# Masked graph attention layer followed by a top-two mixture-of-experts feed-forward layer

A Trainium2 kernel in raw Bass, and a series of changes to it. Each change is traced through the code, then its result is given.

The attention phase works through 32 groups of four tiles: SP loads, turns and stores rows, PE multiplies into PSUM, and ACT, DVE and Pool evacuate, normalise and split values into fp16 high and low parts. The router phase ranks the second choices, and the shared phase runs one expert over all rows while pair rows are scattered into `slots_dram`. The routed phase then processes 80 units, 56 of 512 rows and 24 of 256. For each, SP loads transposed rows and pair numbers, PE computes `hidden` and `output`, ACT applies Gelu, DVE writes low parts and `y_sb`, and Pool scatters the result to `pairs_dram`. Counting semaphores order the engines, and `combine_phase` adds the weighted pairs to `x_res`.

## The inputs

The reference program's inputs, by name, type and shape:

~~~text
x: float32 [128, 128, 128]
adj: float32 [128, 128, 128]
L0_gnn_Wq: float32 [128, 128]
L0_gnn_bq: float32 [128]
L0_gnn_Wk: float32 [128, 128]
L0_gnn_bk: float32 [128]
L0_gnn_Wv: float32 [128, 128]
L0_gnn_bv: float32 [128]
L0_gnn_Wo: float32 [128, 128]
L0_gnn_bo: float32 [128]
L0_ffn_Wr: float32 [128, 8]
L0_ffn_W1s: float32 [128, 512]
L0_ffn_b1s: float32 [512]
L0_ffn_W2s: float32 [512, 128]
L0_ffn_b2s: float32 [128]
L0_ffn_W1p: float32 [8, 128, 512]
L0_ffn_b1p: float32 [8, 512]
L0_ffn_W2p: float32 [8, 512, 128]
L0_ffn_b2p: float32 [8, 128]
~~~

## The kernel

This version passes the check below. Parts that the changes do not touch are left out, as marked.

~~~python
from contextlib import ExitStack
import concourse.bass as bass
from concourse import mybir
ALU = mybir.AluOpType
ACT = mybir.ActivationFunctionType
AX_X = mybir.AxisListType.X
F32 = mybir.dt.float32
U32 = mybir.dt.uint32
I32 = mybir.dt.int32
F16 = mybir.dt.float16
BF16 = mybir.dt.bfloat16
P = 128
NT = 128
GT = 4
NG = NT // GT
H = 8
HD = 16
VW = 2 * HD
HH = H // 2
NEG = -9000000000000000.0
EPS = 1e-5
E = 8
EA = E + 1
FC = 4
F = FC * P
TOP = 2
SHARED = E
UT = GT * P
WHOLE = TOP * NT * P // UT - E
HALF = UT // 2
NU = WHOLE + (TOP * NT * P - WHOLE * UT) // HALF + E
ROW = P + 2
REGION = NT * P + UT
assert REGION % P == 0 and (E - 1) * REGION // P + NT <= 2048
BLANK = E * REGION
SENT = NG - 3
KEPT = NG
SCALE_COLS = (NT + 1) * E
XS = 64.0
WS = 64.0
HS = 16.0
def attention_phase(nc, ctx, d, x_res, x_rows, row_words, logits, rt, row_sent, xT_dram, slots_dram):
    def sb(name, shape, dt=F32):
        return ctx.enter_context(nc.sbuf_tensor(name, shape, dt))
    def ps(name, shape, dt=F32):
        return ctx.enter_context(nc.psum_tensor(name, shape, dt))
    def sem(name):
        return ctx.enter_context(nc.semaphore(name))
    ident = sb("ident", [P, P])
    ident16 = sb("ident16", [P, P], F16)
# ... lines 51 to 71 left out
    QT = sb("QT", [P, 2, GT * P])
    KT = sb("KT", [P, 2, 2, GT * P])
    V = sb("V", [P, 2, GT, H, VW])
# ... lines 75 to 94 left out
    S = ps("S", [P, 4, 512])
    PT = ps("PT", [P, HH, P])
    OD = ps("OD", [P, 512])
    ON = ps("ON", [P, 512])
    M0 = ps("M0", [P, 512])
    S_heads = S[:, :, 0:2 * P].rearrange("p r (e k) -> p r e k", e=2)
    RANK = ON[:, H * VW:H * VW + GT * E].rearrange("p (j e) -> p j e", e=E)
# ... lines 102 to 112 left out
    s = {n: sem(n) for n in names}
    def wait(eng, name, count):
        if not (isinstance(count, int) and count <= 0):
            eng.wait_ge(s[name], count)
    def set_up(eng, g):
        if not isinstance(g, int):
            eng.wait_ge(prep, 4)
    LAST_ROWS = {NG - 2: xnT, NG - 1: QT[:, 1]}
    def rows16(g):
        if isinstance(g, int) and g in LAST_ROWS:
            return LAST_ROWS[g][:, :].bitcast(F16).rearrange("p (j a c) -> p j a c", j=GT, a=2)
        return x16[:]
    def has(g, off=0, n=NG):
        return not isinstance(g, int) or 0 <= g - off < n
    M0_ORDER = [("aT", 2, "aT_sb"), ("out", 2, "x2_done"), ("xT", -1, "xT_sb"),
                ("Q", -1, "q_sb"), ("K", -1, "k_sb"), ("V", -1, "v_sb"), ("lg", 3, "lg_sb")]
    LAST = {(NG - 2, "aT"): S[:, 0], (NG - 2, "out"): S[:, 1], (NG - 1, "aT"): S[:, 2], (NG - 1, "out"): S[:, 3]}
    def last_bank(g, task):
        return LAST.get((g, task), M0) if isinstance(g, int) else M0
# ... lines 132 to 146 left out
    last_turned = {NG - 2: sem("last_turned0"), NG - 1: sem("last_turned1")}
    def rows_turned(eng, g):
        if isinstance(g, int) and g in last_turned:
            eng.wait_ge(last_turned[g], GT * 16)
        else:
            wait(eng, "x2T_in", (g + 1) * GT * 16)
    NCONST = 13
    distance = probs[:, :, :, :].rearrange("p b h k -> p (b h k)").bitcast(I32)[:, 0:SCALE_COLS]
# ... lines 155 to 157 left out
    def _(sp):
# ... lines 159 to 166 left out
        def load_x(g, q):
            if not isinstance(g, int) or g >= 2:
                sp.wait_ge(x_loaded[q], g // 2 * 16 if isinstance(g, int) else (g - q) * 8)
            sp.dma_start(x_res[:, bass.ds(g * GT, GT), :],
                         d["x"][bass.ds(g * GT, GT)].rearrange("b t c -> t b c")).then_inc(x_loaded[q], 16)
        def load_adj(g, q):
            wait(sp, "mask_ready", g - 1)
            sp.dma_start(adj[:, q], d["adj"][bass.ds(g * GT, GT)].rearrange("b t c -> t b c")).then_inc(adj_loaded[q], 16)
        def store_xT(g, q):
            rows_turned(sp, g)
            sp.dma_start(xT_dram[bass.ds(g, 1)].rearrange("o p a t -> p o a t"),
                         xT[:, q].unsqueeze(1)).then_inc(xT_stored[q], 16)
        def keep_rows(g):
            wait(sp, "split_done", g + 1)
            sp.dma_start(x_rows[:, bass.ds(g * GT, GT), 0:2 * P], rows16(g).rearrange("p j a c -> p j (a c)"))\
                .then_inc(s["rows_kept"], 16)
        def turn_rows(g, q):
            done = last_turned[g] if isinstance(g, int) and g in last_turned else s["x2T_in"]
            for j in range(GT):
                sp.dma_start_transpose(xT[:, q, :, j * P:(j + 1) * P], rows16(g)[:, j].rearrange("p a c -> p (a c)"))\
                    .then_inc(done, 16)
# ... lines 188 to 198 left out
        with sp.Fori(3, NG // 2 - 1) as r:
# ... lines 200 to 207 left out
            keep_rows(2 * r - 4)
            turn_rows(2 * r - 4, 0)
        load_adj(NG - 2, 0)
        store_xT(NG - 8, 0)
        keep_rows(NG - 7)
        turn_rows(NG - 7, 1)
        load_adj(NG - 1, 1)
        store_xT(NG - 7, 1)
        keep_rows(NG - 6)
        turn_rows(NG - 6, 0)
        for g in range(NG - 6, NG - 2):
            if g + 1 == NG - 2:
                keep_rows(g + 1)
                store_xT(g, g % 2)
                turn_rows(g + 1, (g + 1) % 2)
            else:
                store_xT(g, g % 2)
                keep_rows(g + 1)
                turn_rows(g + 1, (g + 1) % 2)
        keep_rows(NG - 1)
        turn_rows(NG - 1, 1)
        store_xT(NG - 2, 0)
        store_xT(NG - 1, 1)
        sp.wait_ge(s["rows_kept"], 16 * NG)
        sp.wait_ge(xT_stored[0], 16 * NG // 2)
        sp.wait_ge(xT_stored[1], 16 * NG // 2)
    def pair_blocks(eng, step):
        step(-1, 1)
        step(0, 0)
# ... lines 237 to 245 left out
    def _(pool):
# ... lines 247 to 253 left out
        def norm1(g, q):
# ... lines 255 to 261 left out
            pool.tensor_tensor(xn[:], xg, mv1[:, q, :, 0:1].to_broadcast([P, GT, P]),
                               ALU.subtract).then_inc(s["xc1_done"], 1)
            wait(pool, "rs1_done", g + 1)
            wait(pool, "xc1_done", g + 1)
# ... lines 266 to 273 left out
        def split(g):
# ... lines 275 to 279 left out
            pool.tensor_tensor(xc2[:], x_res[:, bass.ds(g * GT, GT), :], mv2[:, :, 0:1].to_broadcast([P, GT, P]),
                               ALU.subtract).then_inc(s["xc2_done"], 1)
            wait(pool, "rs2_done", g + 1)
            wait(pool, "xc2_done", g + 1)
# ... lines 284 to 296 left out
            wait(pool, "xs2_done", g + 1)
            pool.tensor_copy(rows[:, :, 0], xc2[:]).then_inc(s["hi_done"], 1)
            wait(pool, "hi_done", g + 1)
            pool.tensor_tensor(rows[:, :, 1], xc2[:], rows[:, :, 0], ALU.subtract).then_inc(s["split_done"], 1)
        def mask(g, q):
            pool.wait_ge(adj_loaded[q], (g // 2 + 1) * 16)
            wait(pool, "s_ps", (g - 1) * GT)
            pool.tensor_scalar(negmask[:, q], adj[:, q], 0.0, NEG, ALU.is_le, ALU.mult).then_inc(s["mask_ready"], 1)
        def scatter(g, j, paced=None):
            if paced is not None and paced < NT:
                wait(pool, "s_ps", paced + 1)
            wait(pool, "slot_ready", g + 1)
            wait(pool, "rows_kept", 16 * (g + 1))
            if g:
                pool.wait_ge(row_sent[j], 16 * g)
            pool.indirect_dma_start(slots_dram, bass.IndirectOffsetOnAxis(ap=rt.pair_slot[:, g * GT + j, 0:1], axis=0),
                                    row_words[:, g * GT + j, :], None).then_inc(row_sent[j], 16)
# ... lines 314 to 338 left out
    def _(dve):
# ... lines 340 to 347 left out
        dve.wait_ge(prep, 9)
        dve.tensor_tensor(wr16[:, 1], wr64[:], wr16[:, 0], ALU.subtract).then_inc(prep, 1)
        dve.wait_ge(ids_set, 1)
        dve.tensor_scalar(phase, distance, E - 1, None, ALU.bitwise_and).then_inc(scan_steps, 1)
# ... lines 352 to 363 left out
        def stats1(g, q):
            set_up(dve, g)
            dve.wait_ge(x_loaded[q], (g // 2 + 1) * 16 if isinstance(g, int) else (g - q) * 8 + 16)
            wait(dve, "xn_ready", g - 1)
            wait(dve, "aggr1", g)
            for j in range(GT):
                last = dve.bn_stats(bn1[:, j, :], x_res[:, g * GT + j, :])
            last.then_inc(s["bn1_done"], 1)
        def gather1(g, q):
            wait(dve, "bn1_done", g + 1)
            if not isinstance(g, int):
                dve.memset(turn[:], 0.0)
            for j in range(GT):
                last = dve.bn_aggr(mv1[:, q, j, :], bn1[:, j, :])
            last.then_inc(s["aggr1"], 1)
        def keep_K(g, q):
            wait(dve, "k_ps", g + 1)
            dve.tensor_scalar(KT[:, q, 0], M0[:, :], parity[:, 0:1], kb[:, 0:1], ALU.mult, ALU.add).then_inc(s["k_even"], 1)
        def residual(g, bank=M0):
            wait(dve, "out_ps", g + 1)
            wait(dve, "bias_added", g + 1)
            xg = x_res[:, bass.ds(g * GT, GT), :]
            dve.tensor_tensor(xg, bank[:, :].rearrange("p (j c) -> p j c", j=GT), xg, ALU.add).then_inc(s["x2_done"], 1)
        def stats2(g):
            set_up(dve, g)
            wait(dve, "x2_done", g + 1)
            wait(dve, "aggr2", g)
            for j in range(GT):
                last = dve.bn_stats(bn2[:, j, :], x_res[:, g * GT + j, :])
            last.then_inc(s["bn2_done"], 1)
        def gather2(g):
            set_up(dve, g)
            wait(dve, "bn2_done", g + 1)
            wait(dve, "xs2_done", g)
            for j in range(GT):
                last = dve.bn_aggr(mv2[:, j, :], bn2[:, j, :])
            last.then_inc(s["aggr2"], 1)
# ... lines 401 to 409 left out
        def softmax_shift(t, b):
            wait(dve, "s_ps", t + 1)
            wait(dve, "sub_done", t)
            dve.tensor_reduce(smax[:].rearrange("p (r e) -> p r e", e=2), S_heads, AX_X, ALU.max).then_inc(s["max_done"], 1)
            wait(dve, "max_done", t + 1)
            wait(dve, "pt_ps", 2 * (t - 1))
            dve.tensor_tensor(probs[:, b].rearrange("p (r e) k -> p r e k", e=2), S_heads,
                              smax[:].rearrange("p (r e) -> p r e", e=2).unsqueeze(3).to_broadcast([P, 4, 2, P]),
                              ALU.subtract).then_inc(s["sub_done"], 1)
        def choose(g, q):
            set_up(dve, g)
# ... lines 421 to 496 left out
    def _(act):
        act.wait_ge(prep, 8)
        def evac(task, g, q):
            if task == "xT":
                wait(act, "xT_ps", g + 1)
                act.activation(xnT[:], M0[:, :], ACT.Copy).then_inc(s["xT_sb"], 1)
            elif task == "Q":
                wait(act, "q_ps", g + 1)
                act.activation(QT[:, q], M0[:, :], ACT.Identity, bias=qb[:], scale=0.25).then_inc(s["q_sb"], 1)
            elif task == "K":
                wait(act, "k_ps", g + 1)
                wait(act, "k_even", g + 1)
                act.activation(KT[:, q, 1], M0[:, :], ACT.Identity, bias=kb[:, 1:2],
                               scale=parity[:, 1:2]).then_inc(s["k_sb"], 1)
            elif task == "V":
                wait(act, "v_ps", g + 1)
                act.activation(V[:, q, :, :, 0:HD].rearrange("p j h c -> p (j h) c"),
                               M0[:, :].rearrange("p (j c) -> p j c", c=HD), ACT.Copy).then_inc(s["v_sb"], 1)
            elif task == "aT":
                wait(act, "aT_ps", g + 1)
                act.activation(attnT[:], last_bank(g, task)[:, :], ACT.Copy).then_inc(s["aT_sb"], 1)
            elif task == "lg":
                set_up(act, g)
                wait(act, "lg_ps", g + 1)
                act.activation(logits[:, bass.ds(g * GT, GT), :], M0[:, 0:GT * E].rearrange("p (j e) -> p j e", e=E),
                               ACT.Copy, scale=1.0 / (XS * WS)).then_inc(s["lg_sb"], 1)
        def keep_transposed(t, half):
            wait(act, "pt_ps", 2 * t + half + 1)
            if half == 0:
                wait(act, "pv_ps", t - 1)
            return PT[:, :, :]
        def step(g, q):
            for j in range(GT):
# ... lines 530 to 534 left out
                if has(t, 1, NT):
                    act.activation(pT[:, (j - 1) % 2, 0:HH], keep_transposed(t - 1, 0), ACT.Copy).then_inc(s["pt_sb"], 1)
                if a and has(a[1]):
                    evac(*a)
                if has(t, 1, NT):
                    act.activation(pT[:, (j - 1) % 2, HH:H], keep_transposed(t - 1, 1), ACT.Copy).then_inc(s["pt_sb"], 1)
                if has(t, 0, NT):
                    wait(act, "sub_done", t + 1)
                    pr = probs[:, j % 2]
                    act.activation(pr, pr, ACT.Exp).then_inc(s["exp_done"], 1)
                if has(t, 2, NT):
                    wait(act, "pv_ps", t - 1)
                    act.activation(oT[:], OD[:, 0:2 * P].rearrange("p (a t) -> p a t", a=2), ACT.Copy).then_inc(s["o_sb"], 1)
        def drain():
            evac("lg", NG - 4, 0)
            act.activation(pT[:, 1, 0:HH], keep_transposed(NT - 1, 0), ACT.Copy).then_inc(s["pt_sb"], 1)
            evac("aT", NG - 2, 0)
            act.activation(pT[:, 1, HH:H], keep_transposed(NT - 1, 1), ACT.Copy).then_inc(s["pt_sb"], 1)
            for t in (NT - 2, NT - 1):
                wait(act, "pv_ps", t + 1)
                act.activation(oT[:], OD[:, 0:2 * P].rearrange("p (a t) -> p a t", a=2), ACT.Copy).then_inc(s["o_sb"], 1)
            evac("aT", NG - 1, 1)
            for g in range(NG - 3, NG):
                evac("lg", g, g % 2)
# ... lines 559 to 561 left out
    def _(pe):
# ... lines 563 to 565 left out
        def m0_task(task, g, q, step_g):
# ... lines 567 to 572 left out
            elif task in "QK":
                m0_free(pe, task, step_g)
                mm = pe.matmul(M0[:, :], (wq if task == "Q" else wk)[:], xnT[:], start=True, stop=True)
                mm.then_inc(s["q_ps" if task == "Q" else "k_ps"], 1)
            elif task == "V":
                m0_free(pe, task, step_g)
# ... lines 579 to 686 left out
        def turn_output(t):
            wait(pe, "o_sb", t + 1)
            wait(pe, "norm_done", t)
            for a in range(2):
                mm = pe.transpose(ON[:, a * P:(a + 1) * P], oT[:, a], ident[:])
            mm.then_inc(s["on_ps"], 1)
        def times_V(t):
            wait(pe, "pt_sb", 2 * (t + 1))
            wait(pe, "o_sb", t)
            for a in range(2):
                for r in range(HH):
                    mm = pe.matmul(OD[VW * r:VW * r + VW, a * P:(a + 1) * P], V[:, 1, t % GT, HH * a + r],
                                   pT[:, t % 2, HH * a + r], start=True, stop=True)
            mm.then_inc(s["pv_ps"], 1)
# ... lines 701 to 718 left out
def router_phase(nc, ctx, d, f, rt, logits, row_words, row_sent, xT_dram, slots_dram):
    def sb(name, shape, dt=F32):
        return ctx.enter_context(nc.sbuf_tensor(name, shape, dt))
    def sem(name):
        return ctx.enter_context(nc.semaphore(name))
    CH = 8
    CT = NT // CH
# ... lines 726 to 730 left out
    NB = EA * FC
    bias_rows = sb("bias_rows", [NB, P])
    R = f.Y[:, :].rearrange("p b j c -> p b (j c)")
# ... lines 734 to 747 left out
    def _(sp):
        sp.dma_start(f.hid[:, 0], d["W1s"]).then_inc(w_loaded[0], 16)
        sp.dma_start(f.hid[:, 1].rearrange("p (c d) -> p c d", c=FC),
                     d["W2s"].rearrange("(c p) d -> p c d", p=P)).then_inc(w_loaded[1], 16)
        sp.dma_start(f.ident[:], d["ident"]).then_inc(c_loaded, 16)
        sp.dma_start(bias_rows[0:E * FC], d["b1p"].rearrange("e (c p) -> (e c) p", p=P)).then_inc(c_loaded, 16)
        sp.dma_start(bias_rows[E * FC:EA * FC], d["b1s"].rearrange("(c p) -> c p", p=P)).then_inc(c_loaded, 16)
        sp.dma_start(f.b2s[:], d["b2s"].unsqueeze(0).to_broadcast([P, P])).then_inc(b2_loaded, 16)
        for u in range(2):
            sp.dma_start(f.xT[:, u].unsqueeze(1), xT_dram[u:u + 1].rearrange("o p a t -> p o a t"))\
                .then_inc(f.xT_ready[u], 16)
    @block.scalar
    def _(act):
        for n, parts in enumerate(shared_parts):
            st = f.hid[:, n]
            act.wait_ge(w_loaded[n], 16)
            act.activation(st, st, ACT.Copy, scale=WS).then_inc(w_scaled, 1)
            act.wait_ge(w_scaled, n + 1)
            act.activation(parts[0], st, ACT.Copy).then_inc(w_hi, 1)
        act.wait_ge(biases_ps, 1)
        act.activation(f.biases[:, :, :], f.B6[:, 0:NB].rearrange("p (e c) -> p e c", c=FC), ACT.Copy).then_inc(biases_sb, 1)
        act.wait_ge(diff_ready, 1)
        act.activation(rt.e2[:], diff[:], ACT.Exp).then_inc(exp2_ready, 1)
        act.wait_ge(exp2_ready, 1)
    @block.gpsimd
    def _(pool):
        for g in range(SENT, KEPT):
            if g == KEPT - 1:
                for n, parts in enumerate(shared_parts):
                    pool.wait_ge(w_hi, n + 1)
                    pool.tensor_tensor(parts[1], f.hid[:, n], parts[0], ALU.subtract).then_inc(w_lo, 1)
            for j in range(GT):
                pool.wait_ge(row_sent[j], 16 * g)
                pool.indirect_dma_start(slots_dram, bass.IndirectOffsetOnAxis(ap=rt.pair_slot[:, g * GT + j, 0:1], axis=0),
                                        row_words[:, g * GT + j, :], None).then_inc(row_sent[j], 16)
        for j in range(GT):
            pool.wait_ge(row_sent[j], 16 * KEPT)
        pool.tensor_copy(row_words[:, 0:KEPT * GT, P:P + 1], row_words[:, 0:KEPT * GT, P + 1:P + 2]).then_inc(second_ids, 1)
        pool.wait_ge(second_ids, 1)
        pool.wait_ge(w_lo, 2)
    @block.tensor
    def _(pe):
        pe.wait_ge(c_loaded, 16 * 3)
        pe.transpose(f.B6[:, 0:NB], bias_rows[:], f.ident[0:NB, 0:NB]).then_inc(biases_ps, 1)
        pe.wait_ge(biases_sb, 1)
        pe.wait_ge(pick2_ready, 1)
        for c in range(CH):
            mm = pe.matmul(chunk_counts[:, c:c + 1], pick2[:, c * CT:(c + 1) * CT, :].rearrange("p t e -> p (t e)"),
                           rt.ones[:, 0:1], start=True, stop=True)
        mm.then_inc(counts_ps, 1)
        for b in range(2):
            pe.matmul(R[:, b], rt.before[:], pick2[:, b * NT // 2:(b + 1) * NT // 2, :].rearrange("p t e -> p (t e)"),
                      start=True, stop=False)
            pe.matmul(R_tiles[:, b * NT // 2:(b + 1) * NT // 2], rt.ones[:], counts1.unsqueeze(1).to_broadcast([P, NT // 2, E]),
                      start=False, stop=False)
        pe.wait_ge(counts_sb, 1)
        for c in range(CH):
            for b in range(2):
                first, end = max(c * CT, b * NT // 2), (b + 1) * NT // 2
                if first < end:
                    pe.matmul(R_tiles[:, first:end], counts[:, c], rt.later[:, (first - c * CT) * E:(end - c * CT) * E],
                              start=False, stop=c == (CH if b else CH // 2) - 1)
        pe.matmul(totals, rt.ones[:], counts1, start=True, stop=False)
        for c in range(CH):
            mm = pe.matmul(totals, counts[:, c], rt.later[:, NT * E:(NT + 1) * E], start=False, stop=c == CH - 1)
        mm.then_inc(ranks_ps, 1)
    @block.vector
    def _(dve):
        steps = [0]
        def then(ins):
            steps[0] += 1
            ins.then_inc(routed, 1)
            dve.wait_ge(routed, steps[0])
        def wide(v):
            return v.unsqueeze(2).to_broadcast([P, NT, E])
        def over_tiles(v):
            return v.unsqueeze(1).to_broadcast([P, NT, E])
        keys = over_tiles(rt.keys[:])
        then(dve.tensor_reduce(m2[:], logits[:], AX_X, ALU.max))
        dve.tensor_tensor(diff[:], m2[:], rt.top1[:], ALU.subtract).then_inc(diff_ready, 1)
        then(dve.tensor_tensor(eq, logits[:], wide(m2[:]), ALU.is_equal))
        then(dve.tensor_tensor(eq, eq, keys, ALU.mult))
        then(dve.tensor_reduce(key[:], eq, AX_X, ALU.max))
        dve.tensor_tensor(pick2, wide(key[:]), keys, ALU.is_equal).then_inc(pick2_ready, 1)
        dve.wait_ge(counts_ps, 1)
        dve.tensor_copy(counts, chunk_counts.unsqueeze(2).to_broadcast([P, CH, P])).then_inc(counts_sb, 1)
        dve.wait_ge(ranks_ps, 1)
        then(dve.tensor_tensor(eq, R_tiles, pick2, ALU.mult))
        with nc.allow_low_precision(reason="whole numbers below 2 ** 24"):
            then(dve.tensor_reduce(rt.pair_slot[:, :, 1], eq, AX_X, ALU.add))
        then(dve.tensor_copy(rt.tot[:], totals))
        dve.wait_ge(b2_loaded, 16)
class Ffn:
    def __init__(self, nc, ctx, logits):
        def ps(name, shape, dt=F32):
            return ctx.enter_context(nc.psum_tensor(name, shape, dt))
        def sb(name, shape, dt=F32):
            return ctx.enter_context(nc.sbuf_tensor(name, shape, dt))
        self.w1 = sb("w1", [P, 2, EA, F], F16)
        self.w2 = sb("w2", [P, 2, EA, FC, P], F16)
        self.biases = sb("biases", [P, EA, FC])
        self.b2 = logits[:, :, :].rearrange("p t e -> p (t e)").rearrange("p (e c) -> p e c", c=P)
        self.b2s = sb("b2s_rows", [P, P])
        self.scaled_by_act = FC - 1
        self.hid = sb("hid", [P, FC, F])
        self.Z = ps("Z", [P, FC, UT])
        self.Y = ps("Y", [P, 2, GT, P])
        self.B6 = ps("B6", [P, 512])
        self.B7 = ps("B7", [P, 512])
        self.turn_pool = sb("turn_pool", [P, 2])
        self.h16 = sb("h16", [P, 2, 2, FC, F], F16)
        self.xT = sb("xTu", [P, 2, 2, UT], F16)
        self.ident = sb("ident_f", [P, P])
    def semaphores(self, nc, ctx, kind):
        def sem(name):
            return ctx.enter_context(nc.semaphore(f"{name}_{kind}"))
        self.xT_ready = [sem("xT_ready0"), sem("xT_ready1")]
        self.z_ps, self.gelu_done, self.hi_done, self.lo_done = sem("z_ps"), sem("gelu"), sem("hhi"), sem("hlo")
        self.y_ps, self.y_read, self.took_wait = sem("y_ps"), sem("y_read"), sem("took_wait")
        self.scaled = sem("scaled")
    def take_wait(self, pool, n):
        if not (isinstance(n, int) and n == 0):
            pool.wait_ge(self.took_wait, n)
        pool.tensor_tensor(self.turn_pool[:, 0:1], self.turn_pool[:, 1:2], self.turn_pool[:, 1:2],
                           ALU.add).then_inc(self.took_wait, 1)
    def bank(self, b, c):
        if b % 2 and c >= FC - 2:
            return (self.B6, self.B7)[c - (FC - 2)]
        return self.Z[:, c]
    def hidden(self, pe, u, e, b, w=UT):
        for c in range(FC):
            back = 2 if c >= FC - 2 else 1
            if not (isinstance(u, int) and u < back):
                pe.wait_ge(self.gelu_done, u * FC + (c + 1 - back * FC))
            for n, (k, m) in enumerate(((0, 0), (0, 1), (1, 0))):
                mm = pe.matmul(self.bank(b, c)[:, 0:w], self.w1[:, k, :, c * P:(c + 1) * P][:, e, :], self.xT[:, b, m, 0:w],
                               start=n == 0, stop=n == 2)
            mm.then_inc(self.z_ps, 1)
    def output(self, pe, u, e, b, w=UT):
        pe.wait_ge(self.lo_done, u * FC + FC)
        if not (isinstance(u, int) and u < 2):
            pe.wait_ge(self.y_read, u - 1)
        for j in range(w // P):
            for c in range(FC):
                for n, (k, m) in enumerate(((0, 0), (0, 1), (1, 0))):
                    mm = pe.matmul(self.Y[:, b, j], self.h16[:, b, k, c, j * P:(j + 1) * P], self.w2[:, m, :, c][:, e, :],
                                   start=c == 0 and n == 0, stop=c == FC - 1 and n == 2)
        mm.then_inc(self.y_ps, 1)
    def activate(self, act, u, bias, b, w=UT):
        def hi(c):
            act.wait_ge(self.gelu_done, u * FC + c + 1)
            if c == 0 and not (isinstance(u, int) and u < 2):
                act.wait_ge(self.y_ps, u - 1)
            act.activation(self.h16[:, b, 0, c, 0:w], self.hid[:, c, 0:w], ACT.Copy, scale=HS).then_inc(self.hi_done, 1)
        for c in range(FC):
            act.wait_ge(self.z_ps, u * FC + c + 1)
            if not (isinstance(u, int) and u == 0):
                act.wait_ge(self.lo_done, u * FC + (c + 1 - FC))
            if 0 < c <= self.scaled_by_act:
                hi(c - 1)
            act.activation(self.hid[:, c, 0:w], self.bank(b, c)[:, 0:w], ACT.Gelu, bias=bias[:, c:c + 1],
                           scale=1.0 / (XS * WS)).then_inc(self.gelu_done, 1)
        if self.scaled_by_act == FC:
            hi(FC - 1)
    def lows(self, dve, u, b, w=UT):
        for c in range(FC):
            if c < self.scaled_by_act:
                dve.wait_ge(self.hi_done, u * self.scaled_by_act + c + 1)
            else:
                dve.wait_ge(self.gelu_done, u * FC + c + 1)
                dve.tensor_scalar(self.h16[:, b, 0, c, 0:w], self.hid[:, c, 0:w], HS, None, ALU.mult).then_inc(self.scaled, 1)
                dve.wait_ge(self.scaled, u * (FC - self.scaled_by_act) + c - self.scaled_by_act + 1)
            dve.scalar_tensor_tensor(out=self.h16[:, b, 1, c, 0:w], in0=self.hid[:, c, 0:w], scalar=HS,
                                     in1=self.h16[:, b, 0, c, 0:w], op0=ALU.mult, op1=ALU.subtract).then_inc(self.lo_done, 1)
def shared_phase(nc, ctx, d, f, rt, x_res, pair_weight, x_rows, row_words, row_sent, xT_dram, slots_dram):
    def sb(name, shape, dt=F32):
        return ctx.enter_context(nc.sbuf_tensor(name, shape, dt))
    def sem(name):
        return ctx.enter_context(nc.semaphore(name))
    NW = TOP * E
    NS = 4
    spare = x_rows[:, :, :].rearrange("p t c -> p (t c)")
    stage = spare[:, 0:2 * NS * F].bitcast(F32).rearrange("p (n f) -> p n f", n=NS)
    passed, terms = (spare[0:1, 2 * NS * F + 2 * n * NU * E:2 * NS * F + 2 * (n + 1) * NU * E].bitcast(F32)
                     .rearrange("p (u e) -> p u e", e=E) for n in range(2))
    FREED = 7
    STAGE = 12
    blank = sb("blank", [P, ROW], U32)
    unit_ids = sb("unit_ids", [1, NU])
    den = sb("den", [P, NT])
    count = sb("count", [P, E])
# ... lines 939 to 956 left out
    U = NG
    w_src = [d["W1p"][e] for e in range(E)] + [d["W2p"][e].rearrange("(c p) d -> p c d", p=P) for e in range(E)]
    def w_parts(n):
        return [f.w1[:, k, n] if n < E else f.w2[:, k, n - E].rearrange("p c d -> p (c d)") for k in range(2)]
    def rows_gone(eng):
        for j in range(GT):
            eng.wait_ge(row_sent[j], 16 * (NG + FREED))
    @block.sync
    def _(sp):
        sp.dma_start(f.b2, d["b2p"].unsqueeze(0).to_broadcast([P, E, P])).then_inc(b2_in, 16)
        sp.dma_start(unit_ids[:], d["unit-ids"].unsqueeze(0)).then_inc(c_loaded, 16)
        sp.dma_start(blank[:, P:P + 1], d["no_pair"]).then_inc(c_loaded, 16)
        def stage_weight(n):
            if n >= NS:
                sp.wait_ge(w_split, n - NS + 1)
            st = stage[:, n % NS]
            sp.dma_start(st if n < E else st.rearrange("p (c d) -> p c d", c=FC), w_src[n]).then_inc(w_staged[n % NS], 16)
        def blank_rows(at):
            sp.dma_start(slots_dram[bass.ds(at, UT), :].rearrange("(p j) c -> p j c", p=P),
                         blank[:].unsqueeze(1).to_broadcast([P, GT, ROW])).then_inc(blanked, 16)
        staged = 0
        for u in range(2, U):
            sp.wait_ge(f.z_ps, u * FC - FC)
            sp.dma_start(f.xT[:, u % 2].unsqueeze(1), xT_dram[u:u + 1].rearrange("o p a t -> p o a t"))\
                .then_inc(f.xT_ready[u % 2], 16)
            if u == STAGE:
                rows_gone(sp)
            if u >= STAGE and staged < NW:
                stage_weight(staged)
                staged += 1
            if u == 8:
                sp.wait_ge(c_loaded, 32)
                sp.wait_ge(blank_ready, 1)
                blank_rows(BLANK)
                sp.wait_ge(tails_known, 1)
            if 8 <= u < 8 + E:
                blank_rows(sp.value_load(tail_at[0:1, u - 8:u - 7], min_val=0, max_val=BLANK))
        sp.wait_ge(blanked, 16 * (E + 1))
        sp.wait_ge(b2_added, 1)
    @block.gpsimd
    def _(pool):
        pool.memset(f.turn_pool[:], 0.0)
        pool.memset(blank[:, 0:P], 0)
        pool.memset(blank[:, P + 1:ROW], 0).then_inc(blank_ready, 1)
        def scatter(t, k):
            j = t % GT
            pool.wait_ge(row_sent[j], 16 * (k * NG + t // GT))
            pool.indirect_dma_start(slots_dram, bass.IndirectOffsetOnAxis(ap=rt.pair_slot[:, t, k:k + 1], axis=0),
                                    row_words[:, t, :], None).then_inc(row_sent[j], 16)
        for u in range(NG):
            pool.wait_ge(f.z_ps, u * FC + 1)
            for t in range(u * GT, (u + 1) * GT):
                scatter(t, 1)
        for j in range(GT):
            pool.wait_ge(row_sent[j], 16 * TOP * NG)
    @block.tensor
    def _(pe):
        def unit(u, b):
            pe.wait_ge(f.xT_ready[b], u * 8 + 16 if b == 0 else u * 8 + 8)
            f.hidden(pe, u, SHARED, b)
            if not (isinstance(u, int) and u < 1):
                f.output(pe, u - 1, SHARED, 1 - b)
        unit(0, 0)
        unit(1, 1)
        unit(2, 0)
        unit(3, 1)
        with pe.Fori(2, U // 2) as r:
            unit(2 * r, 0)
            unit(2 * r + 1, 1)
        f.output(pe, U - 1, SHARED, 1)
    @block.scalar
    def _(act):
        def unit(u, b):
            f.activate(act, u, f.biases[:, SHARED], b)
        unit(0, 0)
        unit(1, 1)
        with act.Fori(1, U // 2) as r:
            unit(2 * r, 0)
            unit(2 * r + 1, 1)
    @block.vector
    def _(dve):
        steps = [0]
        def then(ins):
            steps[0] += 1
            ins.then_inc(tables, 1)
            dve.wait_ge(tables, steps[0])
        def add(u, b):
            dve.wait_ge(f.y_ps, u + 1)
            xg = x_res[:, u * GT:(u + 1) * GT, :]
            dve.scalar_tensor_tensor(out=xg, in0=f.Y[:, b], scalar=1.0 / (HS * WS), in1=xg,
                                     op0=ALU.mult, op1=ALU.add).then_inc(f.y_read, 1)
        def weights_of_pairs():
            then(dve.tensor_scalar(den[:], rt.e2[:], 1.0, None, ALU.add))
            then(dve.reciprocal(pair_weight[:, :, 0], den[:]))
            then(dve.tensor_tensor(pair_weight[:, :, 1], rt.e2[:], pair_weight[:, :, 0], ALU.mult))
# ... lines 1052 to 1097 left out
        def split_weight(n):
            hi, lo = w_parts(n)
            dve.wait_ge(w_staged[n % NS], 16 * (n // NS + 1))
            dve.tensor_scalar(hi, stage[:, n % NS], WS, None, ALU.mult).then_inc(w_hi, 1)
            dve.wait_ge(w_hi, n + 1)
            dve.scalar_tensor_tensor(out=lo, in0=stage[:, n % NS], scalar=WS, in1=hi,
                                     op0=ALU.mult, op1=ALU.subtract).then_inc(w_split, 1)
        dve.wait_ge(b2_in, 16)
        dve.tensor_tensor(f.b2, f.b2, f.b2s[:].unsqueeze(1).to_broadcast([P, E, P]), ALU.add).then_inc(b2_added, 1)
# ... lines 1107 to 1122 left out
def routed_phase(nc, ctx, d, f, x_rows, unit_expert, unit_start, slots_dram, pairs_dram):
    def sem(name):
        return ctx.enter_context(nc.semaphore(name))
    f.semaphores(nc, ctx, "r")
    spare = x_rows[:, :, :].rearrange("p t c -> p (t c)")
    NY = 2
    NIN = 8
    LEAD = 6
    f.xT = spare[:, 0:NIN * 2 * UT].rearrange("p (n a t) -> p n a t", n=NIN, a=2)
    at = NIN * 2 * UT
    y_sb = [spare[:, at + n * 2 * UT:at + (n + 1) * 2 * UT].bitcast(F32).rearrange("p (j c) -> p j c", c=P)
            for n in range(NY)]
    at += NY * 2 * UT
    pair_of = [spare[:, at + n * 2 * GT:at + (n + 1) * 2 * GT].bitcast(U32) for n in range(NIN)]
    f.scaled_by_act = FC - 2
    slot_halves = slots_dram.bitcast(F16)
    turned = [sem(f"rows_turned{n}") for n in range(NIN)]
    numbers_in = [sem(f"numbers_in{n}") for n in range(NIN)]
    sent = [sem(f"y_sent{n}") for n in range(NY)]
    block = ctx.enter_context(nc.Block())
    U = NU
    def octets(eng, unit):
        for u in range(NIN):
            unit(u, u, UT, UT)
        with eng.Fori(1, WHOLE // NIN) as r:
            for n in range(NIN):
                unit(NIN * r + n, n, UT, UT)
        for n in range(NIN):
            unit(WHOLE + n, n, HALF, HALF if n >= 1 else UT)
        with eng.Fori(WHOLE // NIN + 1, NU // NIN) as r:
            for n in range(NIN):
                unit(NIN * r + n, n, HALF, HALF)
    def turns(u, n, buffers):
        return (u - n) * (16 // buffers)
    def early(u, n=0):
        return isinstance(u, int) and u < n
    @block.sync
    def _(sp):
        def load(u, n, w, w1):
            if not early(u, LEAD):
                sp.wait_ge(f.y_read, u + 1 - LEAD)
            row = sp.value_load(unit_start[0:1, bass.ds(u, 1)], min_val=0, max_val=BLANK)
            sp.dma_start_transpose(f.xT[:, n, :, 0:w], slot_halves[bass.ds(row, w), 0:2 * P]).then_inc(turned[n], 16)
            sp.dma_start(pair_of[n][:, 0:w // P].unsqueeze(2), slots_dram[bass.ds(row, w), P:P + 1].rearrange("(j p) o -> p j o", p=P),
                         allow_slow_non_contiguous=True)\
                .then_inc(numbers_in[n], 16)
        octets(sp, load)
    @block.gpsimd
    def _(pool):
        def send(u, n, w, w1):
            pool.wait_ge(f.y_read, u + 1)
            pool.wait_ge(numbers_in[n], turns(u, n, NIN) + 16)
            f.take_wait(pool, u)
            for j in range(w // P):
                pool.indirect_dma_start(
                    pairs_dram,
                    bass.IndirectOffsetOnAxis(ap=pair_of[n][:, j:j + 1], axis=0),
                    y_sb[n % NY][:, j], None,
                    bounds_check=TOP * NT * P - 1, oob_is_err=False).then_inc(sent[n % NY], 16)
        octets(pool, send)
        for n in range(NY):
            pool.wait_ge(sent[n], 16 * (WHOLE * GT + (NU - WHOLE) * HALF // P) // NY)
    @block.tensor
    def _(pe):
        def expert(u):
            return pe.value_load(unit_expert[0:1, bass.ds(u, 1)], min_val=0, max_val=E - 1)
        def unit(u, n, w, w1):
            pe.wait_ge(turned[n], turns(u, n, NIN) + 16)
            f.hidden(pe, u, expert(u), n, w)
            if not early(u, 1):
                f.output(pe, u - 1, expert(u - 1), 1 - n % 2, w1)
        octets(pe, unit)
        f.output(pe, U - 1, expert(U - 1), 1, HALF)
    @block.scalar
    def _(act):
        def unit(u, n, w, w1):
            e = act.value_load(unit_expert[0:1, bass.ds(u, 1)], min_val=0, max_val=E - 1)
            f.activate(act, u, f.biases[:, e], n % 2, w)
        octets(act, unit)
    @block.vector
    def _(dve):
        def sends_before(u, n, w):
            if w == UT:
                return turns(u, n, NY) * GT
            return turns(WHOLE, 0, NY) * GT + (turns(u, n, NY) - turns(WHOLE, 0, NY)) * (HALF // P)
        def keep_y(u, n, w):
            e = dve.value_load(unit_expert[0:1, bass.ds(u, 1)], min_val=0, max_val=E - 1)
            dve.wait_ge(f.y_ps, u + 1)
            if not early(u, NY):
                dve.wait_ge(sent[n % NY], sends_before(u, n % NY, w))
            dve.scalar_tensor_tensor(out=y_sb[n % NY][:, 0:w // P], in0=f.Y[:, n % 2, 0:w // P], scalar=1.0 / (HS * WS),
                                     in1=f.b2[:, bass.ds(e, 1)].to_broadcast([P, w // P, P]),
                                     op0=ALU.mult, op1=ALU.add).then_inc(f.y_read, 1)
        def unit(u, n, w, w1):
            f.lows(dve, u, n % 2, w)
            if not early(u, 1):
                keep_y(u - 1, (n - 1) % NIN, w1)
        octets(dve, unit)
        keep_y(U - 1, NIN - 1, HALF)
def combine_phase(nc, ctx, x_res, pair_weight, pairs_dram, out):
    def sem(name):
        return ctx.enter_context(nc.semaphore(name))
    CT = 8
    NB = 3
    y = ctx.enter_context(nc.sbuf_tensor("y_pairs", [P, NB, TOP, CT, P], F32))
    loaded = [sem(f"pairs_in{n}") for n in range(NB)]
    first_added, both_added, stored = sem("first_added"), sem("both_added"), sem("stored")
    block = ctx.enter_context(nc.Block())
    steps = NT // CT
    pairs = pairs_dram[0:TOP * NT * P, :].rearrange("(k p t) c -> p k t c", k=TOP, p=P)
    @block.sync
    def _(sp):
        for i in range(steps):
            if i >= NB:
                sp.wait_ge(both_added, i - NB + 1)
            for k in range(TOP):
                sp.dma_start(y[:, i % NB, k], pairs[:, k, i * CT:(i + 1) * CT, :]).then_inc(loaded[i % NB], 16)
    @block.scalar
    def _(act):
        for i in range(steps):
            act.wait_ge(both_added, i + 1)
            act.dma_start(out[i * CT:(i + 1) * CT].rearrange("b t c -> t b c"),
                          x_res[:, i * CT:(i + 1) * CT, :]).then_inc(stored, 16)
        act.wait_ge(stored, 16 * steps)
    @block.vector
    def _(dve):
        for i in range(steps):
            dve.wait_ge(loaded[i % NB], 16 * TOP * (i // NB + 1))
            for k in range(TOP):
                if k:
                    dve.wait_ge(first_added, i + 1)
                for t in range(CT):
                    xt = x_res[:, i * CT + t, :]
                    ins = dve.scalar_tensor_tensor(out=xt, in0=y[:, i % NB, k, t],
                                                   scalar=pair_weight[:, i * CT + t, k:k + 1], in1=xt,
                                                   op0=ALU.mult, op1=ALU.add)
                ins.then_inc(both_added if k else first_added, 1)
class Routing:
    def __init__(self, nc, ctx):
        def sb(name, shape, dt=F32):
            return ctx.enter_context(nc.sbuf_tensor(name, shape, dt))
# ... lines 1264 to 1275 left out
def build(nc, d, out):
    xT_dram = nc.dram_tensor("xT_dram", (NG, P, 2, UT), F16).ap()
    slots_dram = nc.dram_tensor("slots_dram", (BLANK + UT, ROW), U32).ap()
    pairs_dram = nc.dram_tensor("pairs_dram", (TOP * NT * P, P), F32).ap()
    with ExitStack() as whole:
        def sb(name, shape, dt=F32, ctx=whole):
            return ctx.enter_context(nc.sbuf_tensor(name, shape, dt))
        x_res = sb("x_res", [P, NT, P])
        pair_weight = sb("pair_weight", [P, NT, TOP])
        with ExitStack() as mid:
# ... lines 1286 to 1289 left out
            row_sent = [mid.enter_context(nc.semaphore(f"row_sent{i}")) for i in range(GT)]
# ... lines 1291 to 1302 left out
_INS = ["x", "adj"] + ["L0_gnn_" + n for n in ("Wq", "bq", "Wk", "bk", "Wv", "bv", "Wo", "bo")] + \
       ["L0_ffn_" + n for n in ("Wr", "W1s", "b1s", "W2s", "b2s", "W1p", "b1p", "W2p", "b2p")]
def kernel(**inputs):
# ... lines 1306 to 1322 left out
    for name, a in arrays.items():
        fed[f"in_{name}_dram"] = a
        d[name.split("_")[-1] if name in _INS else name] = nc.dram_tensor(
            f"in_{name}_dram", a.shape, _mybir.dt.from_np(a.dtype), kind="ExternalInput").ap()
    out = nc.dram_tensor("out_0_dram", (NT, P, P), _mybir.dt.float32, kind="ExternalOutput").ap()
# ... lines 1328 to 1331 left out
~~~

## The check

Each version is built for the chip and then run in the instruction-level simulator with its race detector on. The run must end, and the outputs must be finite and agree with the reference within bounds. A version can fail by a data race (a PSUM bank conflict among them), a semaphore race, a deadlock, NaN or inf, wrong values, a read of memory that it has not written, or a refusal by the build. The simulator fills memory that was never written with NaN and refuses most reads of bytes that still belong to an earlier tile.

## Change 1, to the kernel above

~~~diff
--- before.py
+++ after.py
@@ -35,6 +35,7 @@
 BLANK = E * REGION
 SENT = NG - 3
 KEPT = NG
+LATE = 2
 SCALE_COLS = (NT + 1) * E
 XS = 64.0
 WS = 64.0
@@ -856,6 +857,7 @@
         self.B7 = ps("B7", [P, 512])
         self.turn_pool = sb("turn_pool", [P, 2])
         self.h16 = sb("h16", [P, 2, 2, FC, F], F16)
+        self.pieces = [self.h16[:, b] for b in range(2)]
         self.xT = sb("xTu", [P, 2, 2, UT], F16)
         self.ident = sb("ident_f", [P, P])
     def semaphores(self, nc, ctx, kind):
@@ -870,6 +872,8 @@
             pool.wait_ge(self.took_wait, n)
         pool.tensor_tensor(self.turn_pool[:, 0:1], self.turn_pool[:, 1:2], self.turn_pool[:, 1:2],
                            ALU.add).then_inc(self.took_wait, 1)
+    def piece(self, b):
+        return self.pieces[b % len(self.pieces)]
     def bank(self, b, c):
         if b % 2 and c >= FC - 2:
             return (self.B6, self.B7)[c - (FC - 2)]
@@ -890,15 +894,15 @@
         for j in range(w // P):
             for c in range(FC):
                 for n, (k, m) in enumerate(((0, 0), (0, 1), (1, 0))):
-                    mm = pe.matmul(self.Y[:, b, j], self.h16[:, b, k, c, j * P:(j + 1) * P], self.w2[:, m, :, c][:, e, :],
+                    mm = pe.matmul(self.Y[:, b % 2, j], self.piece(b)[:, k, c, j * P:(j + 1) * P], self.w2[:, m, :, c][:, e, :],
                                    start=c == 0 and n == 0, stop=c == FC - 1 and n == 2)
         mm.then_inc(self.y_ps, 1)
     def activate(self, act, u, bias, b, w=UT):
         def hi(c):
             act.wait_ge(self.gelu_done, u * FC + c + 1)
-            if c == 0 and not (isinstance(u, int) and u < 2):
-                act.wait_ge(self.y_ps, u - 1)
-            act.activation(self.h16[:, b, 0, c, 0:w], self.hid[:, c, 0:w], ACT.Copy, scale=HS).then_inc(self.hi_done, 1)
+            if c == 0 and not (isinstance(u, int) and u < len(self.pieces)):
+                act.wait_ge(self.y_ps, u + 1 - len(self.pieces))
+            act.activation(self.piece(b)[:, 0, c, 0:w], self.hid[:, c, 0:w], ACT.Copy, scale=HS).then_inc(self.hi_done, 1)
         for c in range(FC):
             act.wait_ge(self.z_ps, u * FC + c + 1)
             if not (isinstance(u, int) and u == 0):
@@ -915,10 +919,10 @@
                 dve.wait_ge(self.hi_done, u * self.scaled_by_act + c + 1)
             else:
                 dve.wait_ge(self.gelu_done, u * FC + c + 1)
-                dve.tensor_scalar(self.h16[:, b, 0, c, 0:w], self.hid[:, c, 0:w], HS, None, ALU.mult).then_inc(self.scaled, 1)
+                dve.tensor_scalar(self.piece(b)[:, 0, c, 0:w], self.hid[:, c, 0:w], HS, None, ALU.mult).then_inc(self.scaled, 1)
                 dve.wait_ge(self.scaled, u * (FC - self.scaled_by_act) + c - self.scaled_by_act + 1)
-            dve.scalar_tensor_tensor(out=self.h16[:, b, 1, c, 0:w], in0=self.hid[:, c, 0:w], scalar=HS,
-                                     in1=self.h16[:, b, 0, c, 0:w], op0=ALU.mult, op1=ALU.subtract).then_inc(self.lo_done, 1)
+            dve.scalar_tensor_tensor(out=self.piece(b)[:, 1, c, 0:w], in0=self.hid[:, c, 0:w], scalar=HS,
+                                     in1=self.piece(b)[:, 0, c, 0:w], op0=ALU.mult, op1=ALU.subtract).then_inc(self.lo_done, 1)
 def shared_phase(nc, ctx, d, f, rt, x_res, pair_weight, x_rows, row_words, row_sent, xT_dram, slots_dram):
     def sb(name, shape, dt=F32):
         return ctx.enter_context(nc.sbuf_tensor(name, shape, dt))
@@ -1134,6 +1138,9 @@
             for n in range(NY)]
     at += NY * 2 * UT
     pair_of = [spare[:, at + n * 2 * GT:at + (n + 1) * 2 * GT].bitcast(U32) for n in range(NIN)]
+    at += NIN * 2 * GT
+    f.pieces = f.pieces + [spare[:, at + n * 2 * FC * UT:at + (n + 1) * 2 * FC * UT].rearrange("p (k c t) -> p k c t", k=2, c=FC)
+                           for n in range(2)]
     f.scaled_by_act = FC - 2
     slot_halves = slots_dram.bitcast(F16)
     turned = [sem(f"rows_turned{n}") for n in range(NIN)]
@@ -1148,7 +1155,7 @@
             for n in range(NIN):
                 unit(NIN * r + n, n, UT, UT)
         for n in range(NIN):
-            unit(WHOLE + n, n, HALF, HALF if n >= 1 else UT)
+            unit(WHOLE + n, n, HALF, HALF if n >= LATE else UT)
         with eng.Fori(WHOLE // NIN + 1, NU // NIN) as r:
             for n in range(NIN):
                 unit(NIN * r + n, n, HALF, HALF)
@@ -1189,15 +1196,16 @@
         def unit(u, n, w, w1):
             pe.wait_ge(turned[n], turns(u, n, NIN) + 16)
             f.hidden(pe, u, expert(u), n, w)
-            if not early(u, 1):
-                f.output(pe, u - 1, expert(u - 1), 1 - n % 2, w1)
+            if not early(u, LATE):
+                f.output(pe, u - LATE, expert(u - LATE), (n - LATE) % NIN, w1)
         octets(pe, unit)
-        f.output(pe, U - 1, expert(U - 1), 1, HALF)
+        for u in range(U - LATE, U):
+            f.output(pe, u, expert(u), u % NIN, HALF)
     @block.scalar
     def _(act):
         def unit(u, n, w, w1):
             e = act.value_load(unit_expert[0:1, bass.ds(u, 1)], min_val=0, max_val=E - 1)
-            f.activate(act, u, f.biases[:, e], n % 2, w)
+            f.activate(act, u, f.biases[:, e], n, w)
         octets(act, unit)
     @block.vector
     def _(dve):
@@ -1214,11 +1222,12 @@
                                      in1=f.b2[:, bass.ds(e, 1)].to_broadcast([P, w // P, P]),
                                      op0=ALU.mult, op1=ALU.add).then_inc(f.y_read, 1)
         def unit(u, n, w, w1):
-            f.lows(dve, u, n % 2, w)
-            if not early(u, 1):
-                keep_y(u - 1, (n - 1) % NIN, w1)
+            f.lows(dve, u, n, w)
+            if not early(u, LATE):
+                keep_y(u - LATE, (n - LATE) % NIN, w1)
         octets(dve, unit)
-        keep_y(U - 1, NIN - 1, HALF)
+        for u in range(U - LATE, U):
+            keep_y(u, u % NIN, HALF)
 def combine_phase(nc, ctx, x_res, pair_weight, pairs_dram, out):
     def sem(name):
         return ctx.enter_context(nc.semaphore(name))
~~~

The change makes output and keep_y trail hidden by two units in the routed phase and adds two buffers in spare, giving four pieces. Two things are to be checked: whether the y_ps wait in activate holds each piece until output has read its previous contents, and whether output and keep_y use each unit's own width around WHOLE.

In the routed phase `f.pieces` has four entries, and unit u passes b = u % 8, so `piece(b)` is entry u % 4, last used by unit u - 4. `hi(0)` waits for `y_ps` to reach `u + 1 - len(self.pieces)`, which is u - 3. `output` adds one on its last matmul, and matmuls complete in program order (the Trainium skill, "TensorE: Matmul & The Clock Gate"), so that count means output(u - 4) has read its piece. DVE's writes follow `hi(0)`: chunks 0 and 1 wait for `hi_done`, chunks 2 and 3 for Gelus that ACT issues after it. The new pieces start at element 10304 of `spare`, where `pair_of` ends. In the shared phase two entries give the wait u - 1.

`WHOLE` is 56. Units 56 and 57 pass `UT` as w1, for units 54 and 55. From unit 58 on w1 is `HALF`, for units 56 and later, and the closing calls for 78 and 79 pass `HALF`. `sends_before` gives 1728 for unit 54, 27 whole sends of 64, and 1792 for unit 56, 28 of them. Each unit gets its own width.

Verdict: it passes the check.

Result: the version passed the check.

## Change 2, on top of change 1

~~~diff
--- before.py
+++ after.py
@@ -855,7 +855,6 @@
         self.Y = ps("Y", [P, 2, GT, P])
         self.B6 = ps("B6", [P, 512])
         self.B7 = ps("B7", [P, 512])
-        self.turn_pool = sb("turn_pool", [P, 2])
         self.h16 = sb("h16", [P, 2, 2, FC, F], F16)
         self.pieces = [self.h16[:, b] for b in range(2)]
         self.xT = sb("xTu", [P, 2, 2, UT], F16)
@@ -865,13 +864,8 @@
             return ctx.enter_context(nc.semaphore(f"{name}_{kind}"))
         self.xT_ready = [sem("xT_ready0"), sem("xT_ready1")]
         self.z_ps, self.gelu_done, self.hi_done, self.lo_done = sem("z_ps"), sem("gelu"), sem("hhi"), sem("hlo")
-        self.y_ps, self.y_read, self.took_wait = sem("y_ps"), sem("y_read"), sem("took_wait")
+        self.y_ps, self.y_read = sem("y_ps"), sem("y_read")
         self.scaled = sem("scaled")
-    def take_wait(self, pool, n):
-        if not (isinstance(n, int) and n == 0):
-            pool.wait_ge(self.took_wait, n)
-        pool.tensor_tensor(self.turn_pool[:, 0:1], self.turn_pool[:, 1:2], self.turn_pool[:, 1:2],
-                           ALU.add).then_inc(self.took_wait, 1)
     def piece(self, b):
         return self.pieces[b % len(self.pieces)]
     def bank(self, b, c):
@@ -999,7 +993,6 @@
         sp.wait_ge(b2_added, 1)
     @block.gpsimd
     def _(pool):
-        pool.memset(f.turn_pool[:], 0.0)
         pool.memset(blank[:, 0:P], 0)
         pool.memset(blank[:, P + 1:ROW], 0).then_inc(blank_ready, 1)
         def scatter(t, k):
@@ -1138,7 +1131,6 @@
             for n in range(NY)]
     at += NY * 2 * UT
     pair_of = [spare[:, at + n * 2 * GT:at + (n + 1) * 2 * GT].bitcast(U32) for n in range(NIN)]
-    at += NIN * 2 * GT
     f.pieces = f.pieces + [spare[:, at + n * 2 * FC * UT:at + (n + 1) * 2 * FC * UT].rearrange("p (k c t) -> p k c t", k=2, c=FC)
                            for n in range(2)]
     f.scaled_by_act = FC - 2
@@ -1176,17 +1168,19 @@
         octets(sp, load)
     @block.gpsimd
     def _(pool):
-        def send(u, n, w, w1):
+        def send(u, n, w):
             pool.wait_ge(f.y_read, u + 1)
             pool.wait_ge(numbers_in[n], turns(u, n, NIN) + 16)
-            f.take_wait(pool, u)
             for j in range(w // P):
+                if j == 2 and u + LATE + 1 < U:
+                    pool.wait_ge(f.z_ps, (u + LATE + 1) * FC + 3)
                 pool.indirect_dma_start(
                     pairs_dram,
                     bass.IndirectOffsetOnAxis(ap=pair_of[n][:, j:j + 1], axis=0),
                     y_sb[n % NY][:, j], None,
                     bounds_check=TOP * NT * P - 1, oob_is_err=False).then_inc(sent[n % NY], 16)
-        octets(pool, send)
+        for u in range(NU):
+            send(u, u % NIN, UT if u < WHOLE else HALF)
         for n in range(NY):
             pool.wait_ge(sent[n], 16 * (WHOLE * GT + (NU - WHOLE) * HALF // P) // NY)
     @block.tensor
~~~

The change removes turn_pool and take_wait, unrolls send with a z_ps wait before its third transfer, and carves the added pieces without advancing at past pair_of. Two things are to be checked: whether the z_ps count awaited in send can be reached without that send's remaining transfers, and whether the added pieces and pair_of never hold live data in the same bytes.

When send(u) reaches its third transfer it has seen `y_read` at u + 1, from keep_y(u). DVE issues that after lows(u + 2), whose last chunk waited for `gelu_done` at (u + 3) * 4. The awaited `z_ps` count, (u + 3) * 4 + 3, is the third chunk of hidden(u + 3), and its Gelu waits are at most (u + 2) * 4 + 2. Its rows come from load(u + 3), which needs `y_read` only at u - 2. The first DVE wait on this send's own count is in keep_y(u + 2). The count is reached without the remaining transfers.

`pair_of` starts at element 10240 of `spare` and ends at 10303. `at` is not advanced, so the first added piece starts at 10240 too, and its first chunk runs to 10751. SP's load(2) writes `pair_of[2]`, 10256 to 10263, and signals `numbers_in[2]`, on which only Pool waits. ACT's `hi(0)` for unit 2 writes piece 2 over those bytes, held by `z_ps`, `lo_done` and `gelu_done`, none of which covers the number load. The two writes race, and `send` could read hidden values as row indices.

Verdict: it fails with a data race.

Result: the version failed with a data race.

~~~text
RaceCondition: Single-core race (core 0)
WRITE(x_rows) without proper synchronization with prior op WRITE(x_rows) that updates numbers_in2 to 16, but this WRITE only waited on numbers_in2 >= 0. The prior op is SDMA packets on HWDGE queue of SP (qSPDynamicHW) engines 0,1,2,3,4,5,6,7,8,9,10,11,12,13,14,15 (#340 on engine 0).
Prior Instruction I-7321 :  SP DMACopy out=[dt.uint32@x_rows_set+5128:[[16640, 128], [1, 4], [1, 1]], R64[SP_bcreg0_lo:SP_bcreg0_hi]] in=[dt.uint32@slots_dram_set:R[SP_tmp_7319][[130, 128], [16640, 4], [1, 1]], R64[SP_bcreg0_lo:SP_bcreg0_hi]] queue=qSPDynamicHW mode=Copy oob_is_err=True cce_op=AluOpType.bypass single_packet=False ant_dge_precooked=True  update:S[numbers_in2]+=16
[cut]
~~~

## Change 3, to the kernel above

~~~diff
--- before.py
+++ after.py
@@ -995,7 +995,6 @@
         sp.wait_ge(b2_added, 1)
     @block.gpsimd
     def _(pool):
-        pool.memset(f.turn_pool[:], 0.0)
         pool.memset(blank[:, 0:P], 0)
         pool.memset(blank[:, P + 1:ROW], 0).then_inc(blank_ready, 1)
         def scatter(t, k):
~~~

The change deletes the memset of turn_pool at the start of the shared phase's Pool program and leaves take_wait as it was. Two things are to be checked: whether blank_ready still reports that blank's memsets are complete, and whether turn_pool[:, 1:2] has been written before the tensor_tensor in take_wait reads it.

`blank_ready` is raised once, by `pool.memset(blank[:, P + 1:ROW], 0).then_inc(blank_ready, 1)`, and SP waits for 1 before it copies `blank`. The deleted memset stood ahead of both `blank` memsets and carried no increment. Each Pool core finishes its share of one instruction before it starts the next, and an instruction completes when all eight cores are done (the Trainium skill, "GPSIMD Engine Reference"). Both memsets cover the same partitions, so the increment on the second still reports both.

`take_wait` reads `self.turn_pool[:, 1:2]` as both inputs and writes `self.turn_pool[:, 0:1]`. `Ffn.__init__` only allocates `turn_pool`, and the deleted memset was the one printed line that wrote column 1. The routed phase's send(0) calls `f.take_wait(pool, 0)`, which skips its wait and issues the add at once. That add reads bytes which nobody has written as `turn_pool`; whether they are fresh or left by an earlier tensor, the check refuses the read. No printed line reads column 0, so on a chip the outputs would be unharmed and only the simulator's rule is broken.

Verdict: it reads memory that it has not written, or goes out of bounds.

Result: the version read memory that it had not written, or went out of bounds.

~~~text
RuntimeError: Attempt to read data for sbuf tensor turn_pool (id: 74) accessed memory that's potentially conflicting with
  - pT (line 44, 
~~~

## Change 4, on top of change 1

~~~diff
--- before.py
+++ after.py
@@ -855,7 +855,6 @@
         self.Y = ps("Y", [P, 2, GT, P])
         self.B6 = ps("B6", [P, 512])
         self.B7 = ps("B7", [P, 512])
-        self.turn_pool = sb("turn_pool", [P, 2])
         self.h16 = sb("h16", [P, 2, 2, FC, F], F16)
         self.pieces = [self.h16[:, b] for b in range(2)]
         self.xT = sb("xTu", [P, 2, 2, UT], F16)
@@ -865,13 +864,8 @@
             return ctx.enter_context(nc.semaphore(f"{name}_{kind}"))
         self.xT_ready = [sem("xT_ready0"), sem("xT_ready1")]
         self.z_ps, self.gelu_done, self.hi_done, self.lo_done = sem("z_ps"), sem("gelu"), sem("hhi"), sem("hlo")
-        self.y_ps, self.y_read, self.took_wait = sem("y_ps"), sem("y_read"), sem("took_wait")
+        self.y_ps, self.y_read = sem("y_ps"), sem("y_read")
         self.scaled = sem("scaled")
-    def take_wait(self, pool, n):
-        if not (isinstance(n, int) and n == 0):
-            pool.wait_ge(self.took_wait, n)
-        pool.tensor_tensor(self.turn_pool[:, 0:1], self.turn_pool[:, 1:2], self.turn_pool[:, 1:2],
-                           ALU.add).then_inc(self.took_wait, 1)
     def piece(self, b):
         return self.pieces[b % len(self.pieces)]
     def bank(self, b, c):
@@ -999,7 +993,6 @@
         sp.wait_ge(b2_added, 1)
     @block.gpsimd
     def _(pool):
-        pool.memset(f.turn_pool[:], 0.0)
         pool.memset(blank[:, 0:P], 0)
         pool.memset(blank[:, P + 1:ROW], 0).then_inc(blank_ready, 1)
         def scatter(t, k):
@@ -1176,17 +1169,19 @@
         octets(sp, load)
     @block.gpsimd
     def _(pool):
-        def send(u, n, w, w1):
+        def send(u, n, w):
             pool.wait_ge(f.y_read, u + 1)
             pool.wait_ge(numbers_in[n], turns(u, n, NIN) + 16)
-            f.take_wait(pool, u)
             for j in range(w // P):
+                if j == 2 and u + LATE + 1 < U:
+                    pool.wait_ge(f.z_ps, (u + LATE + 1) * FC + 3)
                 pool.indirect_dma_start(
                     pairs_dram,
                     bass.IndirectOffsetOnAxis(ap=pair_of[n][:, j:j + 1], axis=0),
                     y_sb[n % NY][:, j], None,
                     bounds_check=TOP * NT * P - 1, oob_is_err=False).then_inc(sent[n % NY], 16)
-        octets(pool, send)
+        for u in range(NU):
+            send(u, u % NIN, UT if u < WHOLE else HALF)
         for n in range(NY):
             pool.wait_ge(sent[n], 16 * (WHOLE * GT + (NU - WHOLE) * HALF // P) // NY)
     @block.tensor
~~~

The change removes turn_pool and take_wait, unrolls send over all units, and has Pool wait on z_ps before the third transfer of a whole unit. Two things are to be checked: whether hidden can reach the awaited z_ps count without that send's remaining transfers, and whether the sent counts from the unrolled loop match those that sends_before expects.

The condition `j == 2` occurs only in whole units, since a half unit has two transfers. By then send(u) has seen `y_read` at u + 1, and DVE issued keep_y(u) after lows(u + 2), whose chunk 3 waited for `gelu_done` at (u + 3) * 4. The awaited count, `(u + LATE + 1) * FC + 3`, is the third chunk of hidden(u + 3). That chunk and the two before it need `gelu_done` at most (u + 2) * 4 + 2, already met, and rows from load(u + 3), which waits at most for `y_read` at u - 2, also met. The first DVE wait on this send's increments is in keep_y(u + 2). No circle forms.

The loop visits units 0 to 79 in order, with four transfers up to unit 55 and two after, on `sent[u % 2]`. A whole unit adds 64 and a half unit 32. `sends_before` gives (u - u % 2) * 32 for whole units, 64 for each earlier unit of that parity. At unit 56 it gives 1792, 28 times 64, and then 32 per half unit. Pool's closing wait is 28 * 64 + 12 * 32 = 2176 per semaphore, exactly what arrives.

Verdict: it passes the check.

Result: the version passed the check.

## Change 5, on top of change 4

~~~diff
--- before.py
+++ after.py
@@ -1141,12 +1141,14 @@
     sent = [sem(f"y_sent{n}") for n in range(NY)]
     block = ctx.enter_context(nc.Block())
     U = NU
-    def octets(eng, unit):
+    def whole_units(eng, unit):
         for u in range(NIN):
             unit(u, u, UT, UT)
         with eng.Fori(1, WHOLE // NIN) as r:
             for n in range(NIN):
                 unit(NIN * r + n, n, UT, UT)
+    def octets(eng, unit):
+        whole_units(eng, unit)
         for n in range(NIN):
             unit(WHOLE + n, n, HALF, HALF if n >= LATE else UT)
         with eng.Fori(WHOLE // NIN + 1, NU // NIN) as r:
@@ -1188,19 +1190,24 @@
     def _(pe):
         def expert(u):
             return pe.value_load(unit_expert[0:1, bass.ds(u, 1)], min_val=0, max_val=E - 1)
+        chosen = [None] * NIN
         def unit(u, n, w, w1):
             pe.wait_ge(turned[n], turns(u, n, NIN) + 16)
-            f.hidden(pe, u, expert(u), n, w)
+            chosen[n] = expert(u)
+            f.hidden(pe, u, chosen[n], n, w)
             if not early(u, LATE):
-                f.output(pe, u - LATE, expert(u - LATE), (n - LATE) % NIN, w1)
-        octets(pe, unit)
+                e = chosen[(n - LATE) % NIN] if n >= LATE or isinstance(u, int) and u >= WHOLE + LATE else expert(u - LATE)
+                f.output(pe, u - LATE, e, (n - LATE) % NIN, w1)
+        whole_units(pe, unit)
+        for u in range(WHOLE, U):
+            unit(u, u % NIN, HALF, HALF if u >= WHOLE + LATE else UT)
         for u in range(U - LATE, U):
-            f.output(pe, u, expert(u), u % NIN, HALF)
+            f.output(pe, u, chosen[u % NIN], u % NIN, HALF)
     @block.scalar
     def _(act):
         def unit(u, n, w, w1):
             e = act.value_load(unit_expert[0:1, bass.ds(u, 1)], min_val=0, max_val=E - 1)
-            f.activate(act, u, f.biases[:, e], n, w)
+            f.activate(act, u, f.biases[:, e], n % 2, w)
         octets(act, unit)
     @block.vector
     def _(dve):
@@ -1217,12 +1224,11 @@
                                      in1=f.b2[:, bass.ds(e, 1)].to_broadcast([P, w // P, P]),
                                      op0=ALU.mult, op1=ALU.add).then_inc(f.y_read, 1)
         def unit(u, n, w, w1):
-            f.lows(dve, u, n, w)
-            if not early(u, LATE):
-                keep_y(u - LATE, (n - LATE) % NIN, w1)
+            f.lows(dve, u, n % 2, w)
+            if not early(u, 1):
+                keep_y(u - 1, (n - 1) % NIN, w1)
         octets(dve, unit)
-        for u in range(U - LATE, U):
-            keep_y(u, u % NIN, HALF)
+        keep_y(U - 1, NIN - 1, HALF)
 def combine_phase(nc, ctx, x_res, pair_weight, pairs_dram, out):
     def sem(name):
         return ctx.enter_context(nc.semaphore(name))
~~~

The change keeps expert registers in chosen, unrolls PE's half units, indexes activate and lows by n % 2, and makes keep_y trail by one unit while output trails by LATE. Two things are to be checked: whether output reads the same piece that activate and lows wrote for that unit, and whether the w1 passed to keep_y is the width of unit u - 1.

`activate` and `lows` now receive n % 2, so every unit writes `pieces[0]` or `pieces[1]`, each rewritten after two units. `hi(0)` still skips its `y_ps` wait for u < 4, because `len(self.pieces)` is four. PE issues hidden(2) before output(0), and output(0) reads `piece(0)`, which is `h16[:, 0]`. ACT issues `hi(0)` of unit 2 once `z_ps` is 10, `lo_done` 6 and `gelu_done` 9, none of which needs output(0) to have run. It writes chunk 0 of `h16[:, 0]` while output(0) may still read it, so the race on `h16` stands at unit 2. A second fault comes later: output(2), in PE's unit 4, reads `pieces[2]`, which neither writer fills.

For keep_y, `octets` passes `HALF if n >= LATE else UT`. Unit 57 has n = 1 and passes `UT`, although unit 56 is a half unit. keep_y(56) then also reads `Y[:, 0, 2:4]` left by unit 54, into columns that send(56) does not transfer, and `sends_before` is 1792 for either width. That width is wrong, but it is met long after the race.

Verdict: it fails with a data race.

Result: the version failed with a data race.

~~~text
RaceCondition: Single-core race (core 0)
WRITE(h16) without proper synchronization with prior op READ(h16) which is PE instruction #6441, but this WRITE is only synchronized with PE instructions through #6433.
Prior Instruction I-9347 :  PE Matmult out=[dt.float32@Y_set:[[1024, 128], [1, 128]]] in=[dt.float16@w2_set:R[PE_tmp_9345][[9216, 128], [1, 128]], dt.float16@h16_set:[[8192, 128], [1, 128]]] start_tensor_calc=False stop_tensor_calc=False tile_size=(128, 128) tile_position=(0, 0) 
Current Instruction I-14575 : ACT Activation wait:S[gelu_r]>=9 out=[dt.float16@h16_set:[[8192, 128], [1, 512]]] in=[dt.float32@hid_set:[[2048, 128], [1, 512]], 0, 16, 0] func=ActivationFunctionType.Copy  update:S[hhi_r]++1
~~~

## Change 6, on top of change 4

~~~diff
--- before.py
+++ after.py
@@ -1141,12 +1141,14 @@
     sent = [sem(f"y_sent{n}") for n in range(NY)]
     block = ctx.enter_context(nc.Block())
     U = NU
-    def octets(eng, unit):
+    def whole_units(eng, unit):
         for u in range(NIN):
             unit(u, u, UT, UT)
         with eng.Fori(1, WHOLE // NIN) as r:
             for n in range(NIN):
                 unit(NIN * r + n, n, UT, UT)
+    def octets(eng, unit):
+        whole_units(eng, unit)
         for n in range(NIN):
             unit(WHOLE + n, n, HALF, HALF if n >= LATE else UT)
         with eng.Fori(WHOLE // NIN + 1, NU // NIN) as r:
@@ -1188,14 +1190,19 @@
     def _(pe):
         def expert(u):
             return pe.value_load(unit_expert[0:1, bass.ds(u, 1)], min_val=0, max_val=E - 1)
+        chosen = [None] * NIN
         def unit(u, n, w, w1):
             pe.wait_ge(turned[n], turns(u, n, NIN) + 16)
-            f.hidden(pe, u, expert(u), n, w)
+            chosen[n] = expert(u)
+            f.hidden(pe, u, chosen[n], n, w)
             if not early(u, LATE):
-                f.output(pe, u - LATE, expert(u - LATE), (n - LATE) % NIN, w1)
-        octets(pe, unit)
+                e = chosen[(n - LATE) % NIN] if n >= LATE or isinstance(u, int) and u >= WHOLE + LATE else expert(u - LATE)
+                f.output(pe, u - LATE, e, (n - LATE) % NIN, w1)
+        whole_units(pe, unit)
+        for u in range(WHOLE, U):
+            unit(u, u % NIN, HALF, HALF if u >= WHOLE + LATE else UT)
         for u in range(U - LATE, U):
-            f.output(pe, u, expert(u), u % NIN, HALF)
+            f.output(pe, u, chosen[u % NIN], u % NIN, HALF)
     @block.scalar
     def _(act):
         def unit(u, n, w, w1):
~~~

The change has PE keep each unit's expert register in chosen for the later output call, reloading it only where needed, and unrolls PE's half units. Two things are to be checked: whether each chosen entry still holds unit u - LATE's expert when output uses it, and whether the unrolled units get the same buffer indices and widths as octets gives the other engines.

Each PE unit stores its own `value_load` in `chosen[n]`, and the entry is assigned again only eight units later, while output uses it two units later. In units 2 to 7, and for n >= 2 inside the `Fori` body, `chosen[n - 2]` was set earlier in the same pass, for unit u - 2. For n = 0 and 1 in the loop, Python would supply an entry traced in another octet, and there the code calls `expert(u - LATE)` instead. Units 56 and 57, just after the loop, reload too, for 54 and 55. From 58 on every unit is unrolled, so unit 64 takes `chosen[6]` from 62, and the closing calls take entries 6 and 7 from 78 and 79.

`WHOLE` is 56, a multiple of eight, so `u % NIN` equals the n that `octets` passes. Widths agree: `HALF` for 56 to 79, with w1 `UT` at 56 and 57 and `HALF` from 58. The semaphore counts follow u: at unit 79 the `turned[7]` wait is 72 * 2 + 16 = 160, ten loads of 16. PE stays matched with the other engines.

Verdict: it passes the check.

Result: the version passed the check.
